# First full version of the conditioned LoRA-FFN kernel: raw five-engine schedule with split f32r matmuls and folded per-batch weights

A Trainium2 kernel in raw Bass, reviewed for correctness before it was run.

## The reference

~~~python
import numpy as np
import jax
import jax.numpy as jnp
def _softmax(x, axis=-1):
    return jax.nn.softmax(x, axis=axis)
def _gelu(x):
    return jax.nn.gelu(x, approximate=True)
def _silu(x):
    return jax.nn.silu(x)
def _sigmoid(x):
    return jax.nn.sigmoid(x)
def _layernorm(x, axis=-1, eps=1e-05):
    m = jnp.mean(x, axis=axis, keepdims=True)
    v = jnp.var(x, axis=axis, keepdims=True)
    return (x - m) / jnp.sqrt(v + eps)
def _scatter_add(tgt, idx, src, axis=0):
    return tgt.at[idx].add(src)
def _segment_sum(src, seg, n):
    return jax.ops.segment_sum(src, seg, n)
kernel_name = 'mk_adaln_ffn_d1_seqx_r2_a35757'
def setup_inputs(seed: int=0):
    np.random.seed(seed)
    _w = jnp.asarray
    def _rec_inputs():
        import jax
        import jax.numpy as jnp
        _rk = jax.random.key(seed)
        x = 0.5 + 0.2887 * jax.random.normal(jax.random.fold_in(_rk, 1), (8, 1024, 512), jnp.float32)
        _lenS = 1024 - jax.random.randint(jax.random.fold_in(_rk, 7), (8,), 0, max(1, 1024 // 4) + 1, jnp.int32)
        _lenS2 = 1024 - jax.random.randint(jax.random.fold_in(_rk, 8), (8,), 0, max(1, 1024 // 4) + 1, jnp.int32)
        condB_zX = jax.random.uniform(jax.random.fold_in(_rk, 11), (8,), jnp.float32, 0.0, 0.983423)
        condB_zY = jax.random.uniform(jax.random.fold_in(_rk, 12), (8,), jnp.float32, 0.0, 0.979075)
        condB_zR = jax.random.uniform(jax.random.fold_in(_rk, 13), (8,), jnp.float32, 0.0, 0.9968)
        return (x, condB_zX, condB_zY, condB_zR)
    x, condB_zX, condB_zY, condB_zR = _rec_inputs()
    def _L0_cond_setup():
        import jax, jax.numpy as jnp
        import numpy as np
        key = jax.random.key(seed)
        k1, k2, k3, k4 = jax.random.split(key, 4)
        B, H, W = (64, 512, 512)
        return {'y': jax.random.uniform(k1, (B, H, W), dtype=jnp.float32), 'zX': jax.random.uniform(k2, (B, 1), dtype=jnp.float32), 'zY': jax.random.uniform(k3, (B, 1), dtype=jnp.float32), 'zR': jax.random.uniform(k4, (B, 1), dtype=jnp.float32), 'dx': 1, 'dy': 1}
    _L0_cond_all = _L0_cond_setup()
    _L0_cond_in = {k: v for k, v in _L0_cond_all.items() if k in ()}
    del _L0_cond_all
    def _L0_ffn_setup():
        import jax, jax.numpy as jnp
        import numpy as np
        LORA_DIM = 16
        LORA_TOKEN_INDEX = 1
        B, S, D, H = (4, 1024, 512, 2048)
        key = jax.random.key(seed)
        ks = jax.random.split(key, 6)
        x = jax.random.normal(ks[0], (B, S, D), dtype=jnp.float32)
        W1 = jax.random.normal(ks[1], (H, D), dtype=jnp.float32) * 0.02
        b1 = jnp.zeros((H,), dtype=jnp.float32)
        W2 = jax.random.normal(ks[2], (D, H), dtype=jnp.float32) * 0.02
        b2 = jnp.zeros((D,), dtype=jnp.float32)
        scale = jnp.asarray(0.001, dtype=jnp.float32)
        return {'x': x, 'W1': W1, 'b1': b1, 'W2': W2, 'b2': b2, 'scale': scale}
    _L0_ffn_all = _L0_ffn_setup()
    _L0_ffn_in = {k: v for k, v in _L0_ffn_all.items() if k in ('W1', 'b1', 'W2', 'b2', 'scale')}
    del _L0_ffn_all
    return {'x': x, 'condB_zX': condB_zX, 'condB_zY': condB_zY, 'condB_zR': condB_zR, 'L0_ffn_W1': _L0_ffn_in['W1'], 'L0_ffn_b1': _L0_ffn_in['b1'], 'L0_ffn_W2': _L0_ffn_in['W2'], 'L0_ffn_b2': _L0_ffn_in['b2'], 'L0_ffn_scale': _L0_ffn_in['scale']}
def reference(x, condB_zX, condB_zY, condB_zR, L0_ffn_W1, L0_ffn_b1, L0_ffn_W2, L0_ffn_b2, L0_ffn_scale):
    import jax
    import jax.numpy as jnp
    def _L0_cond_ref(y, zX, zY, zR, dx, dy):
        import jax, jax.numpy as jnp
        import numpy as np
        yp_x = jnp.pad(y, ((0, 0), (0, 0), (1, 1)), mode='reflect')
        lap_x = (yp_x[:, :, :-2] - 2.0 * y + yp_x[:, :, 2:]) / (dx * dx)
        yp_y = jnp.pad(y, ((0, 0), (1, 1), (0, 0)), mode='reflect')
        lap_y = (yp_y[:, :-2, :] - 2.0 * y + yp_y[:, 2:, :]) / (dy * dy)
        du_dt = zX[:, :, None] * lap_x + zY[:, :, None] * lap_y + zR[:, :, None] * y * (1.0 - y)
        return du_dt
    def _L0_ffn_ref(x, W1, b1, W2, b2, scale):
        import jax, jax.numpy as jnp
        import numpy as np
        LORA_DIM = 16
        LORA_TOKEN_INDEX = 1
        B, S, D, H = (4, 1024, 512, 2048)
        Bx, Sx, Dx = x.shape
        Hx = W1.shape[0]
        lt = jax.lax.dynamic_slice_in_dim(x, LORA_TOKEN_INDEX, LORA_DIM, axis=1)
        even = lt[:, ::2, :]
        odd = lt[:, 1::2, :]
        m1 = (even[:, :4, :, None] * odd[:, :4, None, :]).reshape(Bx, Hx, Dx)
        m2 = (even[:, 4:, :, None] * odd[:, 4:, None, :]).reshape(Bx, Dx, Hx)
        h = jnp.einsum('bsd,hd->bsh', x, W1) + scale * jnp.einsum('bsd,bhd->bsh', x, m1) + b1
        h = jax.nn.gelu(h, approximate=False)
        out = jnp.einsum('bsh,oh->bso', h, W2) + scale * jnp.einsum('bsh,boh->bso', h, m2) + b2
        return out
    x = x + _L0_ffn_ref(_L0_cond_ref(x, condB_zX[:, None], condB_zY[:, None], condB_zR[:, None], 1, 1), L0_ffn_W1, L0_ffn_b1, L0_ffn_W2, L0_ffn_b2, L0_ffn_scale)
    return x
_drawn_inputs = setup_inputs
def setup_inputs(seed=0):
    import zlib
    import numpy as np
    out = dict(_drawn_inputs(seed))
    spreads = {'L0_ffn_b1': (0.0, 0.1), 'L0_ffn_b2': (0.0, 0.1)}
    factors = {'condB_zR': 3.461}
    for name, (base, spread) in spreads.items():
        noise = np.random.default_rng([zlib.crc32(name.encode()), seed]).standard_normal(out[name].shape)
        drawn = base * np.exp(spread * noise) if base else spread * noise
        out[name] = jnp.asarray(drawn.astype(out[name].dtype))
    for name, factor in factors.items():
        out[name] = (out[name] * factor).astype(out[name].dtype)
    return out
~~~

## The kernel

A first version; none has passed the check yet.

The kernel computes the reaction-diffusion conditioning of x in a transposed layout and folds the two LoRA terms into W1 and W2 once per batch. It then runs both FFN matmuls over 16 half-batches of 512 tokens and 16 hidden chunks. Each fp32 operand is split into an f32r high part and an f32r remainder, so three matmuls replace one full-precision product. The next batch's weights and the next half's tokens are prepared while the current half is multiplied, spread over steps by `w_step`, `p_step` and `sc_step`. All ordering is by hand-placed semaphores.

~~~python
import concourse.bass as bass
from concourse import mybir
from contextlib import ExitStack
def adaln_ffn_kernel(nc: bass.Bass, xT, x, zX, zY, zR, w1, b1, w2, b2, scale, out):
    f32 = mybir.dt.float32
    f32r = mybir.dt.float32r
    ALU = mybir.AluOpType
    ACT = mybir.ActivationFunctionType
    B, S, D = 8, 1024, 512
    NH = 2 * B
    NK = 16
    G = NH * NK
    NP = 8
    NST = 3
    DRAM_EP = nc.dram_tensor("ep_scratch", (B * 8, D), f32, kind="Internal").ap()
    def w_step(n):
        b, k = divmod(n, NK)
        return k - 2 if b == 0 else 16 * (2 * b - 1) + 2 + int(1.75 * k)
    def p_step(m):
        H, n = divmod(m, NP)
        return -1 if H == 0 else 16 * (H - 1) + 1 + int(1.7 * n)
    def sc_step(b):
        return -1 if b == 0 else 16 * (2 * b - 2) + 6
    ctx = ExitStack()
    with ctx:
        def sb(name, shape, dt=f32):
            return ctx.enter_context(nc.sbuf_tensor(name, shape, dt))
        def sem(name):
            return ctx.enter_context(nc.semaphore(name))
        Wh = sb("Wh", [128, NK, 1024], f32r)
        Wl = sb("Wl", [128, NK, 1024], f32r)
        yh = sb("yh", [128, 2, 4, 512], f32r)
        yl = sb("yl", [128, 2, 4, 512], f32r)
        gh = sb("gh", [128, 2, 512], f32r)
        gl = sb("gl", [128, 2, 512], f32r)
        stg = sb("stg", [128, NST, 1024])
        EB = sb("EB", [128, 2, 1024])
        xr = sb("xr", [128, 4, 512])
        b2t = sb("b2t", [128, 512])
        X = sb("X", [128, 2, 6, 130])
        T = sb("T", [128, 2, 4, 64])
        XS = sb("XS", [128, 6, 18])
        SC = sb("SC", [128, 2, 4, 8])
        b1t = sb("b1t", [128, NK])
        zt = sb("zt", [128, 5, B])
        zn = sb("zn", [64, 6])
        po = [ctx.enter_context(nc.psum_tensor(f"po{t}", [128, 512], f32)) for t in range(4)]
        ph = [ctx.enter_context(nc.psum_tensor(f"ph{t}", [128, 512], f32)) for t in range(4)]
        s_l1 = sem("s_l1")
        s_l2 = sem("s_l2")
        s_o = sem("s_o")
        s_ge = sem("s_ge")
        s_gh = sem("s_gh")
        s_gl = sem("s_gl")
        s_st = sem("s_st")
        s_wh = sem("s_wh")
        s_wl = sem("s_wl")
        s_af = sem("s_af")
        s_y = sem("s_y")
        s_yh = sem("s_yh")
        s_yl = sem("s_yl")
        s_ev = sem("s_ev")
        s_xb = sem("s_xb")
        s_sc = sem("s_sc")
        s_v = sem("s_v")
        s_ep = sem("s_ep")
        d_c = sem("d_c")
        d_zn = sem("d_zn")
        d_b2 = sem("d_b2")
        d_N = sem("d_N")
        d_ep = sem("d_ep")
        d_xs = sem("d_xs")
        d_st = [sem(f"d_st{i}") for i in range(NST)]
        d_eb = [sem(f"d_eb{i}") for i in range(2)]
        d_X = [sem(f"d_X{i}") for i in range(2)]
        d_xr = [sem(f"d_xr{i}") for i in range(4)]
        d_out = [sem(f"d_out{i}") for i in range(4)]
        N = xr[0:64, 0:3, :]
        nW = xr[0:64, 3, :]
        nA = EB[0:64, 1, 0:512]
        nB = EB[0:64, 1, 512:1024]
        block = ctx.enter_context(nc.Block())
        queue = []
        def at(step, fn):
            queue.append((step, len(queue), fn))
        def rows(dst, b, t0, n, s):
            def src(p0, np_, d0, nd):
                return bass.AP(xT.tensor, (b * D + d0) * S + t0, [[4 * S, np_], [S, nd], [1, n]])
            return [(dst[1:127, :, :], src(1, 126, 3, 6)),
                    (dst[0:1, 1:6, :], src(0, 1, 0, 5)), (dst[0:1, 0:1, :], src(0, 1, 1, 1)),
                    (dst[127:128, 0:5, :], src(127, 1, 507, 5)), (dst[127:128, 5:6, :], src(127, 1, 510, 1))]
        def load_X(i):
            def fn(e):
                H, tile = divmod(i, 4)
                b, t0 = H // 2, (H % 2) * 512 + 128 * tile
                if i >= 2:
                    e.wait_ge(s_y, 2 * (i - 2) + 2)
                lo = 1 if t0 == 0 else 0
                hi = 129 if t0 + 128 == S else 130
                for dst, src in rows(X[:, i % 2, :, lo:hi], b, t0 - 1 + lo, hi - lo, None):
                    e.dma_start(dst, src).then_inc(d_X[i % 2], 16)
            at(-5 if i < 2 else p_step(2 * (i - 2) + 1) + 0.7, fn)
        def load_XS(b):
            def fn(e):
                if b:
                    e.wait_ge(s_sc, b)
                for dst, src in rows(XS[:, :, :], b, 0, 18, None):
                    e.dma_start(dst, src).then_inc(d_xs, 16)
            at(-8 if b == 0 else sc_step(b - 1) + 1.5, fn)
        def load_stg(n):
            def fn(e):
                k = n % NK
                if n >= NST:
                    e.wait_ge(s_wl, n - NST + 1)
                e.dma_start(stg[:, n % NST, 0:512], w1[k]).then_inc(d_st[n % NST], 16)
                e.dma_start(stg[:, n % NST, 512:1024], w2[k]).then_inc(d_st[n % NST], 16)
            at(-6 if n < NST else w_step(n - NST) + 2, fn)
        def load_EB(v):
            def fn(e):
                b, j = divmod(v, 4)
                if v == 0:
                    e.wait_ge(d_ep, 16)
                if v >= 2:
                    e.wait_ge(s_st, 4 * (v - 2) + 4)
                r = 8 * b
                e.dma_start(EB[:, v % 2, 0:512], DRAM_EP[r + j:r + j + 1, :].broadcast_to([128, 512]))\
                 .then_inc(d_eb[v % 2], 16)
                e.dma_start(EB[:, v % 2, 512:1024].rearrange("p (i q) -> p i q", i=4),
                            bass.AP(DRAM_EP.tensor, (r + 4) * D + j * 128, [[0, 128], [D, 4], [1, 128]]))\
                 .then_inc(d_eb[v % 2], 16)
            at(-3 if v < 2 else w_step(4 * (v - 2) + 3) + 1, fn)
        def load_xr(H):
            def fn(e):
                b, t0 = H // 2, (H % 2) * 512
                for t in range(4):
                    if H == 0:
                        e.wait_ge(d_ep, 16)
                    else:
                        e.wait_ge(d_out[t], 16 * H)
                    e.dma_start(xr[:, t, :], x[b, t0 + 128 * t:t0 + 128 * (t + 1), :]).then_inc(d_xr[t], 16)
            at(2 if H == 0 else 16 * H + 4, fn)
        def store(H):
            def fn(e):
                b, t0 = H // 2, (H % 2) * 512
                for t in range(4):
                    e.wait_ge(s_ev, 4 * H + t + 1)
                    e.dma_start(out[b, t0 + 128 * t:t0 + 128 * (t + 1), :], xr[:, t, :]).then_inc(d_out[t], 16)
            at(16 * (H + 1) + 1, fn)
        def load_first(e):
            for b in range(B):
                e.dma_start(N[8 * b:8 * b + 8, :, :].rearrange("p a d -> p (a d)"),
                            bass.AP(x.tensor, b * S * D, [[2 * D, 8], [1, 3 * D]])).then_inc(d_N, 16)
            for i, z in enumerate((zX, zY, zR)):
                e.dma_start(zn[:, i:i + 1], bass.AP(z.tensor, 0, [[1, 8], [0, 8], [1, 1]])).then_inc(d_zn, 16)
            e.dma_start(zn[:, 5:6], bass.AP(scale.tensor, 0, [[0, 64], [1, 1]])).then_inc(d_zn, 16)
            for i, z in enumerate((zX, zY, zR)):
                e.dma_start(zt[:, i, :], bass.AP(z.tensor, 0, [[0, 128], [1, 8]])).then_inc(d_c, 16)
            e.dma_start(b1t[:, :].rearrange("p (j c) -> p j c", j=4),
                        b1.rearrange("(j p c) -> p j c", j=4, c=4)).then_inc(d_c, 16)
            e.dma_start(b2t[:, :], bass.AP(b2.tensor, 0, [[0, 128], [1, 512]])).then_inc(d_b2, 16)
        at(-10, load_first)
        def store_ep(e):
            e.wait_ge(s_ep, 1)
            e.dma_start(DRAM_EP[:, :], N[:, 0, :]).then_inc(d_ep, 16)
        at(-4, store_ep)
        for i in range(4 * NH):
            load_X(i)
        for b in range(B):
            load_XS(b)
        for n in range(B * NK):
            load_stg(n)
        for v in range(4 * B):
            load_EB(v)
        for H in range(NH):
            load_xr(H)
            store(H)
        queue.sort(key=lambda q: q[:2])
        @block.sync
        def _(e):
            for _, _, fn in queue:
                fn(e)
            for t in range(4):
                e.wait_ge(d_out[t], 16 * NH)
        w_at, w_after, p_at, p_after, sc_at = {}, {}, {}, {}, {}
        for n in range(B * NK):
            if w_step(n) >= 0:
                w_at.setdefault(w_step(n), []).append(n)
            w_after.setdefault(max(w_step(n) + 1, 0), []).append(n)
        for m in range(NP, NP * NH):
            p_at.setdefault(p_step(m), []).append(m)
            p_after.setdefault(p_step(m) + 1, []).append(m)
        for b in range(1, B):
            sc_at.setdefault(sc_step(b), []).append(b)
        last = G + 1
        @block.gpsimd
        def _(e):
            e.wait_ge(d_b2, 16)
            for H in range(NH):
                for t in range(4):
                    e.wait_ge(d_xr[t], 16 * (H + 1))
                    e.tensor_tensor(xr[:, t, :], xr[:, t, :], b2t[:, :], ALU.add).then_inc(s_xb, 1)
        @block.tensor
        def _(e):
            def l1(g):
                H, k = divmod(g, NK)
                b, h = divmod(H, 2)
                if k == 0:
                    e.wait_ge(s_yl, NP * (H + 1))
                if h == 0:
                    e.wait_ge(s_wl, NK * b + k + 1)
                if g >= 4:
                    e.wait_ge(s_gl, g - 3)
                for c in range(4):
                    wc = slice(128 * c, 128 * c + 128)
                    e.matmul(ph[g % 4][:, :], Wh[:, k, wc], yh[:, h, c, :], start=(c == 0), stop=False)
                    e.matmul(ph[g % 4][:, :], Wh[:, k, wc], yl[:, h, c, :], start=False, stop=False)
                    mm = e.matmul(ph[g % 4][:, :], Wl[:, k, wc], yh[:, h, c, :], start=False, stop=(c == 3))
                mm.then_inc(s_l1, 1)
            def l2(g):
                H, k = divmod(g, NK)
                e.wait_ge(s_gl, g + 1)
                for t in range(4):
                    if k == 0 and H > 0:
                        e.wait_ge(s_ev, 4 * (H - 1) + t + 1)
                    st = slice(128 * t, 128 * t + 128)
                    e.matmul(po[t][:, :], gh[:, g % 2, st], Wh[:, k, 512:1024], start=(k == 0), stop=False)
                    e.matmul(po[t][:, :], gh[:, g % 2, st], Wl[:, k, 512:1024], start=False, stop=False)
                    mm = e.matmul(po[t][:, :], gl[:, g % 2, st], Wh[:, k, 512:1024], start=False, stop=(k == NK - 1))
                    if k == NK - 1:
                        mm.then_inc(s_o, 1)
                        if t == 3:
                            mm = None
                if mm is not None:
                    mm.then_inc(s_l2, 1)
            for g in range(G + 1):
                if g < G:
                    l1(g)
                if g > 0:
                    l2(g - 1)
        def l2_done(e, g):
            H, k = divmod(g, NK)
            if k == NK - 1:
                e.wait_ge(s_o, 4 * (H + 1))
            else:
                e.wait_ge(s_l2, (NK - 1) * H + k + 1)
        @block.scalar
        def _(e):
            def affine(m):
                H, n = divmod(m, NP)
                tile = 4 * H + n // 2
                e.wait_ge(d_X[tile % 2], 80 * (tile // 2 + 1))
                if m:
                    e.wait_ge(s_yl, m)
                o = 1 + 64 * (n % 2)
                e.activation(T[:, 0, :, :], X[:, tile % 2, 1:5, o:o + 64], ACT.Identity,
                             bias=zt[:, 4, H // 2:H // 2 + 1], scale=zt[:, 3, H // 2:H // 2 + 1]).then_inc(s_af, 1)
            def yhi(m):
                H, n = divmod(m, NP)
                e.wait_ge(s_y, m + 1)
                if n == 0 and H >= 2:
                    e.wait_ge(s_l1, NK * (H - 1))
                e.activation(yh[:, H % 2, :, 64 * n:64 * n + 64], T[:, 0, :, :], ACT.Copy).then_inc(s_yh, 1)
            def whi(n):
                b, k = divmod(n, NK)
                e.wait_ge(s_st, n + 1)
                if b:
                    l2_done(e, NK * (2 * b - 1) + k)
                e.activation(Wh[:, k, :], stg[:, n % NST, :], ACT.Copy).then_inc(s_wh, 1)
            e.wait_ge(d_c, 64)
            e.wait_ge(s_v, 4)
            for m in range(NP):
                affine(m)
                if m == 0:
                    whi(0)
                yhi(m)
            for g in range(last):
                if g < G:
                    e.wait_ge(s_l1, g + 1)
                    e.activation(ph[g % 4][:, :], ph[g % 4][:, :], ACT.Gelu,
                                 bias=b1t[:, g % NK:g % NK + 1]).then_inc(s_ge, 1)
                    e.wait_ge(s_ge, g + 1)
                    if g >= 2:
                        l2_done(e, g - 2)
                    e.activation(gh[:, g % 2, :], ph[g % 4][:, :], ACT.Copy).then_inc(s_gh, 1)
                if g == 0:
                    continue
                for n in w_after.get(g - 0, []):
                    whi(n)
                for m in p_after.get(g, []):
                    yhi(m)
                for m in p_at.get(g, []):
                    affine(m)
        @block.vector
        def _(e):
            links = [0]
            def link(ins):
                links[0] += 1
                ins.then_inc(s_v, 1)
            def linked():
                e.wait_ge(s_v, links[0])
            def fold(n):
                b, k = divmod(n, NK)
                j, c = divmod(k, 4)
                v = 4 * b + j
                e.wait_ge(d_st[n % NST], 32 * (n // NST + 1))
                if c == 0:
                    e.wait_ge(d_eb[v % 2], 32 * (v // 2 + 1))
                if k == 0:
                    e.wait_ge(s_sc, b + 1)
                for cd in range(4):
                    sl = slice(128 * cd, 128 * cd + 128)
                    e.scalar_tensor_tensor(stg[:, n % NST, sl], EB[:, v % 2, 128 * c:128 * c + 128],
                                           SC[:, b % 2, cd, j:j + 1], stg[:, n % NST, sl], ALU.mult, ALU.add)
                for i in range(4):
                    sl = slice(512 + 128 * i, 640 + 128 * i)
                    op = e.scalar_tensor_tensor(stg[:, n % NST, sl], EB[:, v % 2, sl],
                                                SC[:, b % 2, c, 4 + i:5 + i], stg[:, n % NST, sl], ALU.mult, ALU.add)
                op.then_inc(s_st, 1)
            def wlo(n):
                e.wait_ge(s_wh, n + 1)
                k = n % NK
                e.tensor_tensor(Wl[:, k, :], stg[:, n % NST, :], Wh[:, k, :].bitcast(f32), ALU.subtract)\
                 .then_inc(s_wl, 1)
            def piece(m):
                H, n = divmod(m, NP)
                b, h = divmod(H, 2)
                tile = 4 * H + n // 2
                x_ = X[:, tile % 2, :, :]
                e.wait_ge(d_X[tile % 2], 80 * (tile // 2 + 1))
                if h == 0 and n == 0:
                    link(e.tensor_copy(x_[:, :, 0:1], x_[:, :, 2:3]))
                if h == 1 and n == 6:
                    link(e.tensor_copy(x_[:, :, 129:130], x_[:, :, 127:128]))
                o = 1 + 64 * (n % 2)
                if m:
                    e.wait_ge(s_y, m)
                link(e.tensor_tensor(T[:, 1, :, :], x_[:, 0:4, o:o + 64], x_[:, 2:6, o:o + 64], ALU.add))
                e.wait_ge(s_af, m + 1)
                link(e.tensor_tensor(T[:, 0, :, :], T[:, 0, :, :], x_[:, 1:5, o:o + 64], ALU.mult))
                linked()
                link(e.scalar_tensor_tensor(T[:, 0, :, :], T[:, 1, :, :], zt[:, 0, b:b + 1], T[:, 0, :, :],
                                            ALU.mult, ALU.add))
                linked()
                link(e.tensor_tensor(T[:, 1, :, :], x_[:, 1:5, o - 1:o + 63], x_[:, 1:5, o + 1:o + 65], ALU.add))
                linked()
                e.scalar_tensor_tensor(T[:, 0, :, :], T[:, 1, :, :], zt[:, 1, b:b + 1], T[:, 0, :, :],
                                       ALU.mult, ALU.add).then_inc(s_y, 1)
            def ylo(m):
                H, n = divmod(m, NP)
                e.wait_ge(s_yh, m + 1)
                sl = slice(64 * n, 64 * n + 64)
                e.tensor_tensor(yl[:, H % 2, :, sl], T[:, 0, :, :], yh[:, H % 2, :, sl].bitcast(f32), ALU.subtract)\
                 .then_inc(s_yl, 1)
            def scalars(b):
                e.wait_ge(d_xs, 80 * (b + 1))
                if b >= 2:
                    e.wait_ge(s_st, NK * (b - 1))
                cen = XS[:, 1:5, 2:17:2]
                o = SC[:, b % 2, :, :]
                tb = T[:, 1, :, 0:8]
                link(e.tensor_scalar(o, cen, zt[:, 3, b:b + 1], zt[:, 4, b:b + 1], ALU.mult, ALU.add))
                link(e.tensor_tensor(tb, XS[:, 0:4, 2:17:2], XS[:, 2:6, 2:17:2], ALU.add))
                linked()
                link(e.tensor_tensor(o, o, cen, ALU.mult))
                linked()
                link(e.scalar_tensor_tensor(o, tb, zt[:, 0, b:b + 1], o, ALU.mult, ALU.add))
                linked()
                link(e.tensor_tensor(tb, XS[:, 1:5, 1:16:2], XS[:, 1:5, 3:18:2], ALU.add))
                linked()
                e.scalar_tensor_tensor(o, tb, zt[:, 1, b:b + 1], o, ALU.mult, ALU.add).then_inc(s_sc, 1)
                e.wait_ge(s_sc, b + 1)
            def glo(g):
                e.wait_ge(s_gh, g + 1)
                e.tensor_tensor(gl[:, g % 2, :], ph[g % 4][:, :], gh[:, g % 2, :].bitcast(f32), ALU.subtract)\
                 .then_inc(s_gl, 1)
            def evac(H):
                for t in range(4):
                    e.wait_ge(s_o, 4 * H + t + 1)
                    e.wait_ge(s_xb, 4 * H + t + 1)
                    e.tensor_tensor(xr[:, t, :], po[t][:, :], xr[:, t, :], ALU.add).then_inc(s_ev, 1)
            def coefficients(z, w):
                link(e.tensor_scalar(z[3], z[2], -1.0, None, ALU.mult))
                link(e.tensor_tensor(z[4], z[0], z[1], ALU.add))
                linked()
                link(e.tensor_scalar(z[4], z[4], -2.0, None, ALU.mult))
                linked()
                link(e.tensor_tensor(z[4], z[4], z[2], ALU.add))
                linked()
            e.wait_ge(d_c, 64)
            coefficients([zt[:, i, :] for i in range(5)], B)
            e.wait_ge(d_zn, 64)
            coefficients([zn[:, i:i + 1] for i in range(5)], 1)
            e.wait_ge(d_N, 16 * B)
            link(e.tensor_tensor(nA, N[:, 0, :], N[:, 2, :], ALU.add))
            link(e.tensor_tensor(nB[:, 1:511], N[:, 1, 0:510], N[:, 1, 2:512], ALU.add))
            link(e.tensor_scalar(nB[:, 0:1], N[:, 1, 1:2], 2.0, None, ALU.mult))
            link(e.tensor_scalar(nB[:, 511:512], N[:, 1, 510:511], 2.0, None, ALU.mult))
            link(e.tensor_scalar(nW, N[:, 1, :], zn[:, 3:4], zn[:, 4:5], ALU.mult, ALU.add))
            linked()
            link(e.tensor_tensor(nW, nW, N[:, 1, :], ALU.mult))
            linked()
            link(e.scalar_tensor_tensor(nW, nB, zn[:, 0:1], nW, ALU.mult, ALU.add))
            linked()
            link(e.scalar_tensor_tensor(nW, nA, zn[:, 1:2], nW, ALU.mult, ALU.add))
            linked()
            e.tensor_scalar(N[:, 0, :].rearrange("p (c q) -> p c q", c=4),
                            nW.rearrange("p (q c) -> p c q", c=4), zn[:, 5:6], None, ALU.mult).then_inc(s_ep, 1)
            scalars(0)
            piece(0)
            fold(0)
            ylo(0)
            wlo(0)
            for m in range(1, NP):
                piece(m)
                ylo(m)
            fold(1)
            for g in range(last):
                if g < G:
                    glo(g)
                if g % NK == 0 and g > 0:
                    evac(g // NK - 1)
                for n in w_after.get(g, []):
                    if n:
                        wlo(n)
                for m in p_after.get(g, []):
                    ylo(m)
                for b in sc_at.get(g, []):
                    scalars(b)
                for n in w_at.get(g, []):
                    fold(n)
                for m in p_at.get(g, []):
                    piece(m)
_INS = ["xT", "x", "zX", "zY", "zR", "w1", "b1", "w2", "b2", "scale"]
def kernel(x, condB_zX, condB_zY, condB_zR, L0_ffn_W1, L0_ffn_b1, L0_ffn_W2, L0_ffn_b2, L0_ffn_scale):
    import numpy as _np
    import concourse.bacc as _bacc
    from concourse import mybir as _mybir
    from concourse.bass_utils import run_bass_kernel_spmd as _run
    x = _np.asarray(x)
    w1 = _np.asarray(L0_ffn_W1).reshape(4, 128, 4, 128, 4).transpose(0, 2, 3, 4, 1).reshape(16, 128, 512)
    w2 = _np.asarray(L0_ffn_W2).reshape(512, 4, 128, 4).transpose(1, 3, 2, 0).reshape(16, 128, 512)
    data = {
        "xT": x.transpose(0, 2, 1), "x": x, "zX": condB_zX, "zY": condB_zY, "zR": condB_zR,
        "w1": w1, "b1": L0_ffn_b1, "w2": w2, "b2": L0_ffn_b2, "scale": _np.asarray(L0_ffn_scale).reshape(1),
    }
    nc = _bacc.Bacc("TRN2", target_bir_lowering=False, num_devices=1)
    arrays, args = {}, []
    for name in _INS:
        a = _np.ascontiguousarray(data[name])
        arrays[f"in_{name}_dram"] = a
        args.append(nc.dram_tensor(f"in_{name}_dram", a.shape, _mybir.dt.from_np(a.dtype), kind="ExternalInput").ap())
    args.append(nc.dram_tensor("out_0_dram", (8, 1024, 512), _mybir.dt.float32, kind="ExternalOutput").ap())
    adaln_ffn_kernel(nc, *args)
    r = _run(nc, [arrays], core_ids=[0])
    return r.results[0]["out_0_dram"]
~~~

## The check

The check is the build for the chip, then a run in the instruction-level simulator with its race detector on. The run must end, and the outputs must be finite and agree with the reference within bounds. The ways it can end:

A. it passes
B. a data race: two accesses to the same memory (SBUF, PSUM or DRAM) that nothing orders, a PSUM bank conflict among them
C. a semaphore race: a wait that different increments can meet, or an increment or clear that is not ordered with a wait and can change what the wait sees
D. deadlock or hang: instructions wait on each other for ever, whether the build finds the cycle, the simulator stops, or the run times out
E. NaN or inf turns up in an output or on the way
F. wrong values: finite, but they differ from the reference by more than the check allows
G. a read of memory that was never written or still holds another tile's data, or an access out of bounds
H. the build refuses the kernel: no space, an operand or instruction that the hardware rules do not allow, or a check of the builder such as low-precision accumulation
I. the chip stops the program with an error

## The review, before the run

**Layouts, checked.**
- `w1[k][q, r*128+p]` is W1[512j+4p+c, 4q+r] with k = 4j+c. This agrees with `yh[:, h, c, :]`, `b1t` and the `fold` slices.
- m2 needs even[4+i, 4a+j] · odd[4+i, 4p+c]. The strided EB load and `SC[:, b % 2, c, 4 + i:5 + i]` give exactly that.
- N holds tokens 2i, 2i+1, 2i+2, so its centres are the even LoRA rows. `XS[:, 1:5, 2:17:2]` holds tokens 2 to 16, the odd rows.
- Reflection is right at d = 0, d = 511 and both token ends.
- z4 = zR − 2(zX+zY) and z3 = −zR match the stencil.

**Space.** SBUF adds up to about 212,000 bytes per partition against about 212,800: tight, but it fits. PSUM takes exactly eight banks. There are 39 semaphores.

**Buffer reuse, checked.**
- X: a load waits for `s_y` of both pieces of its old tile, and `d_X` rises by 80 per load.
- stg: `e.wait_ge(s_wl, n - NST + 1)` covers the last reader.
- EB: the `s_st` wait covers the group two back. nA and nB in slot 1 are protected because load 1 follows load 0's `d_ep` wait on the same queue.
- xr against N: the first load waits for `d_ep`.
- T: `affine` waits for `s_yl`, `piece` waits for `s_y`, and `scalars` waits for its own `s_sc`.
- ph: `l1` waits for `s_gl` of g−4. gh and gl: `l2_done(g - 2)`. po: `s_ev`.
- Dependent Vector operations are separated by `linked()`.

**Prelude order.** ACT issues affine(0), whi(0), yhi(0). Vector issues piece(0), fold(0), ylo(0), wlo(0), then pieces 1 to 7 and fold(1). The sync queue reaches `load_EB(0)` after `s_ep`. The prelude completes with `s_wh` = 1, `s_wl` = 1, `s_yl` = 8 and `s_st` = 2.

**The doubtful place: who issues whi(1).** For batch 0, `w_step(n)` is n−2, so w_step(0) = −2 and w_step(1) = −1. The line `w_after.setdefault(max(w_step(n) + 1, 0), []).append(n)` puts both in one entry: `w_after[0] = [0, 1]`. Chunk 2 goes to `w_after[1]`.

The scalar prelude issues only `whi(0)`, under `if m == 0:`. In the scalar loop, trip 0 runs the gelu and the gh copy, then hits `if g == 0: continue`. That skips `for n in w_after.get(g - 0, [])`. Trip 1 reads `w_after[1] = [2]`. No other line calls `whi`, so whi(1) is never emitted.

The Vector loop does not skip trip 0. After `glo(0)`, its `if n: wlo(n)` issues wlo(1).

The state after l1(0), the gelu and glo(0) is:
- Vector: wlo(1) executes `e.wait_ge(s_wh, n + 1)`, which needs 2; `s_wh` is 1.
- PE: l1(1) has h = 0 and k = 1, so `e.wait_ge(s_wl, NK * b + k + 1)` needs 2; `s_wl` is 1.
- ACT: trip 1 executes `e.wait_ge(s_l1, g + 1)`, which needs 2; `s_l1` is 1. The next s_wh increment, whi(2), stands behind this wait.
- Sync: `load_stg(4)` at step 1 needs `s_wl` ≥ 2. `load_xr(0)` at step 2 is behind it.
- GpSimd: waits for `d_xr[0]`, which sync never reaches.

PE waits for Vector, Vector for ACT, and ACT for PE. No DMA in flight raises any of these counts, so all five engines stop for good.

**Could something fail earlier?** Up to that point every cross-engine access has a wait. The reflect copy writes X column 0 while ACT reads columns 1 to 64, which are disjoint bytes. The main build risk is the `zn` load, with source shape [8, 8, 1] and destination [64, 1], if the builder wants equal shapes. The f32r operands are all written by ACT or Vector into f32r tensors.

**Least trust:** the scalar loop's trip-0 `continue` against `w_after[0]`.

Chances: A 2%, B 3%, C 1%, D 86%, E 0.5%, F 1%, G 0.5%, H 5.5%, I 0.5%.

Forecast: D.

## The result

The version deadlocked.

~~~text
DeadlockException: Deadlock detected!
simulate(): machine quiescent with 67 timeline(s) still parked — deadlock:
  core 0 I-10699: parked on SemWait { wait: SyncWait { sync_type: semaphore, id: 107, ant_name: Some("s_wh"), wait_mode: sem_ge_imm, wait_value: Some(2), wait_reg: None }, receive_overhead_ns: 7 }
  core 0 I-10701: parked on DeviceAcquire { device: Engine { engine: DVE, component: WAIT_STAGE }, role: OTHER, parts: DeviceParts { mask: 65535, mode: 0 } }
  core 0 I-10702: parked on DeviceAcquire { device: Engine { engine: DVE, component: WAIT_STAGE }, role: OTHER, parts: DeviceParts { mask: 65535, mode: 0 } }
  core 0 I-10703: parked on DeviceAcquire { device: Engine { engine: DVE, component: WAIT_STAGE }, role: OTHER, parts: DeviceParts { mask: 65535, mode: 0 } }
  core 0 I-10704: parked on DeviceAcquire { device: Engine { engine: DVE, component: WAIT_STAGE }, role: OTHER, parts: DeviceParts { mask: 65535, mode: 0 } }
  core 0 I-10705: parked on DeviceAcquire { device: Engine { engine: DVE, component: WAIT_STAGE }, role: OTHER, parts: DeviceParts { mask: 65535, mode: 0 } }
  core 0 I-10706: parked on DeviceAcquire { device: Engine { engine: DVE, component: WAIT_STAGE }, role: OTHER, parts: DeviceParts { mask: 65535, mode: 0 } }
  core 0 I-10707: parked on DeviceAcquire { device: Engine { engine: DVE, component: WAIT_STAGE }, role: OTHER, parts: DeviceParts { mask: 65535, mode: 0 } }
  core 0 I-10708: parked on DeviceAcquire { device: Engine { engine: DVE, component: WAIT_STAGE }, role: OTHER, parts: DeviceParts { mask: 65535, mode: 0 } }
  core 0 I-10715: parked on DeviceAcquire { device: Engine { engine: DVE, component: ISSUE_QUEUE }, role: OTHER, parts: DeviceParts { mask: 65535, mode: 0 } }
  core 0 I-1240: parked on SemWait { wait: SyncWait { sync_type: semaphore, id: 131, ant_name: Some("d_xr0"), wait_mode: sem_ge_imm, wait_value: Some(16), wait_reg: None }, receive_overhead_ns: 35 }
  core 0 I-1242: parked on DeviceAcquire { device: Engine { engine: Pool, component: WAIT_STAGE }, role: OTHER, parts: DeviceParts { mask: 65535, mode: 0 } }
  core 0 I-1244: parked on DeviceAcquire { device: Engine { engine: Pool, component: WAIT_STAGE }, role: OTHER, parts: DeviceParts { mask: 65535, mode: 0 } }
  core 0 I-1246: parked on DeviceAcquire { device: Engine { engine: Pool, component: WAIT_STAGE }, role: OTHER, parts: DeviceParts { mask: 65535, mode: 0 } }
  core 0 I-1248: parked on DeviceAcquire { device: Engine { engine: Pool, component: WAIT_STAGE }, role: OTHER, parts: D
~~~

## The repair

A later version passed the same check. Against the failing version:

~~~diff
--- before.py
+++ after.py
@@ -282,10 +282,9 @@
                     if g >= 2:
                         l2_done(e, g - 2)
                     e.activation(gh[:, g % 2, :], ph[g % 4][:, :], ACT.Copy).then_inc(s_gh, 1)
-                if g == 0:
-                    continue
-                for n in w_after.get(g - 0, []):
-                    whi(n)
+                for n in w_after.get(g, []):
+                    if n:
+                        whi(n)
                 for m in p_after.get(g, []):
                     yhi(m)
                 for m in p_at.get(g, []):
~~~

## Why

The fault is one high-part copy, `whi(1)`, that the scalar program never issues. The lines that lose it are `if g == 0:` / `continue`, placed before `for n in w_after.get(g - 0, []):`.

**The arithmetic.** For the first batch `w_step(n)` is n − 2, so chunks 0 and 1 give −2 and −1. The table key is `max(w_step(n) + 1, 0)`, so both fall on key 0: `w_after[0]` is [0, 1] and `w_after[1]` is [2]. The scalar prelude issues only `whi(0)`, under `if m == 0:`. The `continue` drops the whole entry for trip 0, and no later trip reads that key. The vector loop does read it, skipping only chunk 0 with `if n:`, so it emits `wlo(1)`. The two engines therefore issue different sets of chunks from one table.

**The order of events.** After the prelude `s_wh` is 1, `s_wl` is 1 and `s_st` is 2. `l1(0)` runs on the tensor engine, then the Gelu and the copy into `gh` on the scalar engine, then `glo(0)` on the vector engine.

- Vector, trip 0, after `glo(0)`: `wlo(1)` executes `e.wait_ge(s_wh, n + 1)`, which asks for 2. Only `wlo(1)` asks for that value, so the printed wait on `s_wh` with `wait_value: Some(2)` is this one. The DVE entries after it are parked in the wait stage and issue queue.
- Tensor, after `l1(0)`: `l1(1)` waits for `s_wl` ≥ 2, which `wlo(1)` would give.
- Scalar, trip 1: `e.wait_ge(s_l1, g + 1)` asks for 2, which `l1(1)` would give. The next increment of `s_wh`, `whi(2)`, comes after this wait. It also needs `s_st` ≥ 3 from `fold(2)`, which stands behind `wlo(1)` on the vector engine.
- Sync: `load_stg(4)`, at step 1, waits for `s_wl` ≥ 2. `load_xr(0)`, at step 2, is behind it.
- GpSimd: its first wait on `d_xr[0]` asks for 16, which is the printed wait on `d_xr0`.

The increment that vector needs is given by no instruction ahead of these waits.

**The repair.** Removing the `continue` lets trip 0 read `w_after[0]`. There `whi(1)` needs only `s_st` ≥ 2, which `fold(1)` in the vector prelude gives, so `s_wh` becomes 2 and `wlo(1)` proceeds.

The new `if n:` is equally necessary. Without it trip 0 would issue `whi(0)` again and raise `s_wh` to 2 before chunk 1 was copied, so `wlo(1)` could pass too early (not run).

Replacing `g - 0` by `g` changes nothing. The `p_after` and `p_at` loops are also reached on trip 0 now, but their smallest keys are 2 and 1, so they add nothing there.

This is a cure: every chunk now has exactly one `whi`, in rising order, and `wlo` counts on that. The later version passed the check.

**Not settled.** The tool text is cut off, so the parked tensor, scalar and sync instructions are not seen. Their places come from the code.

## On a chip

Yes: the waits are in the engine programs themselves, and no instruction ahead of them gives the missing increment, so the kernel would hang on hardware too. The Trainium skill's page "Debugging Trainium Hangs" lists an unsatisfiable set of semaphore waits as a cause of kernel hangs, ended by the execution timeout; no chip run is shown.

## The review in hindsight

The review found the fault before the run. The deciding step was to evaluate the schedule table at its clamped end, `w_after[0] = [0, 1]`, and then ask of each engine which members it issues. Chunk 0 was found in both preludes and chunk 1 only on the vector side. "No other line calls `whi`, so whi(1) is never emitted" closed the question.

The predicted waits match the two semaphore waits that the tool printed: `s_wh` at 2 on the vector engine and the first `d_xr` wait on GpSimd.

One detail was left out. `whi(2)` is blocked a second time, because it needs `s_st` ≥ 3 from `fold(2)`, which stands behind `wlo(1)` in the vector program. This does not change the forecast. The build risk it named, the shapes of the `zn` load, did not arise: the kernel was built and simulated.

## What to carry to other kernels

When several engines walk the same schedule table, list the members each one issues at the first and last keys, and compare the lists. A clamp such as `max(..., 0)` can gather several items under one key, so a `continue` or a prelude written for one item can lose the others. When an early exit is removed, check which items the prelude has already issued, since a second issue shifts every later count of the semaphore it raises.
